# A change to a kernel

A Trainium2 kernel in Tile for eight cores. Each change is traced through the code before it is run; then its result is given, and at the end why.

## The inputs

From the reference program:

~~~python
kernel_name = 'mk_cond_seq_d1_seqx_r2_beb6f3'
def setup_float32(seed: int=0):
    np.random.seed(seed)
    _w = jnp.asarray
    def _rec_inputs():
        import jax
        import jax.numpy as jnp
        _rk = jax.random.key(0)
        x = 1.648e-05 + 1 * jax.random.normal(jax.random.fold_in(_rk, 1), (2, 2048, 576), jnp.float32)
        _lenS = 2048 - jax.random.randint(jax.random.fold_in(_rk, 7), (2,), 0, max(1, 2048 // 4) + 1, jnp.int32)
        _lenS2 = 2048 - jax.random.randint(jax.random.fold_in(_rk, 8), (2,), 0, max(1, 2048 // 4) + 1, jnp.int32)
        cond_1152 = 0.00914911 + 1.00357 * jax.random.normal(jax.random.fold_in(_rk, 11), (2, 576), jnp.float32)
        return (x, cond_1152)
    x, cond_1152 = _rec_inputs()
    def _L0_cond_setup():
        import jax, jax.numpy as jnp
        import numpy as np
        HID = 576
        HEADS = 16
        HD = HID // HEADS
        MLP = int(HID * 4.0)
        def _ln(x, eps, gamma=None, beta=None):
            mu = jnp.mean(x, axis=-1, keepdims=True)
            var = jnp.mean(jnp.square(x - mu), axis=-1, keepdims=True)
            y = (x - mu) / jnp.sqrt(var + eps)
            if gamma is not None:
                y = y * gamma + beta
            return y
        key = jax.random.key(0)
        ks = jax.random.split(key, 12)
        B, N, C = (8, 512, HID)
        s = lambda k, *sh: jax.random.normal(k, sh, dtype=jnp.float32) * 0.02
        return {'x': jax.random.normal(ks[0], (B, N, C), dtype=jnp.float32), 'c': jax.random.normal(ks[1], (B, C), dtype=jnp.float32), 'w_qkv': s(ks[2], C, 3 * C), 'b_qkv': jnp.zeros((3 * C,), jnp.float32), 'w_proj': s(ks[3], C, C), 'b_proj': jnp.zeros((C,), jnp.float32), 'qn_g': jnp.ones((HD,), jnp.float32), 'qn_b': jnp.zeros((HD,), jnp.float32), 'kn_g': jnp.ones((HD,), jnp.float32), 'kn_b': jnp.zeros((HD,), jnp.float32), 'w1': s(ks[4], C, MLP), 'b1': jnp.zeros((MLP,), jnp.float32), 'w2': s(ks[5], MLP, C), 'b2': jnp.zeros((C,), jnp.float32), 'w_ada': s(ks[6], C, 6 * C), 'b_ada': jnp.zeros((6 * C,), jnp.float32)}
    _L0_cond_all = _L0_cond_setup()
    _L0_cond_in = {k: v for k, v in _L0_cond_all.items() if k in ('w_qkv', 'b_qkv', 'w_proj', 'b_proj', 'qn_g', 'qn_b', 'kn_g', 'kn_b', 'w1', 'b1', 'w2', 'b2', 'w_ada', 'b_ada')}
    del _L0_cond_all
    return {'x': x, 'cond_1152': cond_1152, 'L0_cond_w_qkv': _L0_cond_in['w_qkv'], 'L0_cond_b_qkv': _L0_cond_in['b_qkv'], 'L0_cond_w_proj': _L0_cond_in['w_proj'], 'L0_cond_b_proj': _L0_cond_in['b_proj'], 'L0_cond_qn_g': _L0_cond_in['qn_g'], 'L0_cond_qn_b': _L0_cond_in['qn_b'], 'L0_cond_kn_g': _L0_cond_in['kn_g'], 'L0_cond_kn_b': _L0_cond_in['kn_b'], 'L0_cond_w1': _L0_cond_in['w1'], 'L0_cond_b1': _L0_cond_in['b1'], 'L0_cond_w2': _L0_cond_in['w2'], 'L0_cond_b2': _L0_cond_in['b2'], 'L0_cond_w_ada': _L0_cond_in['w_ada'], 'L0_cond_b_ada': _L0_cond_in['b_ada']}
def setup_inputs():
    return {k: jnp.asarray(v).astype(jnp.bfloat16) for k, v in setup_float32(0).items()}
~~~

## The kernel

This version passes the check below.

~~~python
import contextlib
import numpy as np
import ml_dtypes
import concourse.bass as bass
import concourse.tile as tile
from concourse import mybir
BF = mybir.dt.bfloat16
F32 = mybir.dt.float32
ALU = mybir.AluOpType
ACTF = mybir.ActivationFunctionType
AX = mybir.AxisListType
ET = mybir.EngineType
PSUM = bass.MemoryType.PSUM
GROUPS = [list(range(8))]
C = 576
NT = 16
NCH = 4
CH = 512
NH = 18
SLACK = 400
LIMIT = 40.0
def input_shard_spec():
    cores = ("core_a", "core_b", "hbm")
    return {
        "x": (None, cores, None),
        "L0_cond_w_ada": (None, cores),
        "L0_cond_b_ada": (cores,),
    }
def kernel(tc, ins, outs):
    nc = tc.nc
    x, out = ins["x"], outs[0]
    cond = ins["cond_1152"]
    w_qkv, b_qkv = ins["L0_cond_w_qkv"], ins["L0_cond_b_qkv"]
    w_proj, b_proj = ins["L0_cond_w_proj"], ins["L0_cond_b_proj"]
    qn_g, qn_b, kn_g = ins["L0_cond_qn_g"], ins["L0_cond_qn_b"], ins["L0_cond_kn_g"]
    w1, b1 = ins["L0_cond_w1"], ins["L0_cond_b1"]
    w2, b2 = ins["L0_cond_w2"], ins["L0_cond_b2"]
    w_ada, b_ada = ins["L0_cond_w_ada"], ins["L0_cond_b_ada"]
    bf = ml_dtypes.bfloat16
    cm = np.zeros((128, 384), np.float32)
    cm[:, 0:128] = np.eye(128)
    cm[36, 128:192] = 1
    cm[100, 192:256] = 1
    cm[0, 256:320] = 1
    cm[1, 320:384] = 1
    d_cm = nc.inline_tensor(cm.astype(bf), name="c_mats")
    own_np = np.zeros((8, 2, 1), np.float32)
    for r in range(8):
        own_np[r, r % 2, 0] = 1
    d_own = nc.inline_tensor(own_np.astype(bf), name="c_own")
    with (
        tc.tile_pool(name="const", bufs=1) as cst,
        tc.tile_pool(name="bigp", bufs=2) as bigp,
        tc.tile_pool(name="work", bufs=2) as wk,
        tc.tile_pool(name="small", bufs=4) as sm,
        tc.tile_pool(name="pp", bufs=6) as pp,
        tc.tile_pool(name="post", bufs=1) as po,
        tc.tile_pool(name="ps_s", bufs=2, space=PSUM) as ps_s,
        tc.tile_pool(name="ps_o", bufs=1, space=PSUM) as ps_o,
        tc.tile_pool(name="ps_g", bufs=2, space=PSUM) as ps_g,
    ):
        def gtile(shape, dt=F32):
            return ps_g.tile(shape, dt, name="g", tag="g")
        def otile(i, shape=(128, CH), dt=F32):
            return ps_o.tile(list(shape), dt, name=f"o{i}", tag=f"o{i}")
        def stile(shape=(128, 2, CH), dt=F32):
            return ps_s.tile(list(shape), dt, name="s", tag="s")
        epsc = cst.tile([128, 4], F32, name="epsc")
        nc.vector.memset(epsc[:, 0:1], 1e-6)
        nc.vector.memset(epsc[:, 1:2], 1e-5)
        nc.vector.memset(epsc[:, 2:3], 0.0)
        nc.vector.memset(epsc[:, 3:4], 1.0)
        nc.scalar.preload_act_table_set("natural_log_exp_and_others")
        crow = cst.tile([2, 640], BF, name="crow")
        nc.vector.memset(crow[:, 576:640], 0.0)
        nc.scalar.dma_start(out=crow[:, 0:576], in_=cond[:, :])
        cmat = cst.tile([128, 384], BF, name="cmat")
        nc.sync.dma_start(out=cmat[:], in_=d_cm[:, :])
        ident, dsel, bsel = cmat[:, 0:128], cmat[:, 128:256], cmat[0:2, 256:384]
        xown = cst.tile([128, NCH, C], BF, name="xown")
        def load_x(g):
            for b in range(2):
                nc.sync.dma_start(out=xown[64 * b:64 * b + 64, 2 * g:2 * g + 2, :],
                                  in_=x[b, 128 * g:128 * g + 128, :].rearrange("(c t) n -> t c n", t=64))
        gv = cst.tile([1, 3, 128], BF, name="gv")
        nc.gpsimd.memset(gv[:, 0, :], 1.0)
        nc.gpsimd.memset(gv[:, 1, :], 6.0)
        nc.gpsimd.memset(gv[:, 2, :], 0.0)
        for i, v in enumerate((qn_g, kn_g, qn_b)):
            nc.gpsimd.dma_start(out=gv[:, i, :].rearrange("p (a d) -> p a d", a=2)[:, :, 0:36],
                                in_=v[:].unsqueeze(0).partition_broadcast(2).rearrange("a o d -> o a d"))
        load_x(0)
        wada = po.tile([128, 5, 432], BF, name="wada", tag="hT", bufs=2)
        nc.scalar.dma_start(out=wada[:, 0:4, :], in_=w_ada[0:512, :].rearrange("(k p) n -> p k n", p=128))
        nc.scalar.dma_start(out=wada[0:64, 4, :], in_=w_ada[512:576, :])
        nc.gpsimd.dma_start(out=wada[64:65, 4, :], in_=b_ada[:].unsqueeze(0))
        pid = nc.sync.partition_id()
        hg = pid // 2
        own = cst.tile([2, 1], BF, name="own")
        nc.sync.dma_start(out=own[:], in_=d_own[bass.ds(pid, 1), :, :].rearrange("o a b -> (o a) b"))
        wq = po.tile([128, 5, 432], BF, name="wq", tag="hT", bufs=2)
        gsl = bass.ds(hg, 1)
        wqs = w_qkv[0:512, :].rearrange("(k p) (j g n) -> p k g j n", p=128, j=3, g=4)
        def load_wq(j):
            nc.sync.dma_start(out=wq[:, 0:4, j * 144:(j + 1) * 144],
                              in_=wqs[:, :, gsl, j, :].rearrange("p k o n -> p k (o n)"))
        load_wq(0)
        load_wq(1)
        nc.sync.dma_start(out=wq[0:64, 4, :].rearrange("p (j n) -> p j n", j=3),
                          in_=w_qkv[512:576, :].rearrange("p (j g n) -> p g j n", j=3, g=4)[:, gsl].rearrange("p o j n -> p (o j) n"))
        nc.sync.dma_start(out=wq[64:65, 4, :].rearrange("p (j n) -> p j n", j=3),
                          in_=b_qkv.rearrange("(j g n) -> g j n", j=3, g=4)[gsl])
        load_wq(2)
        load_x(1)
        wproj = cst.tile([128, 8, C], BF, name="wproj")
        for r, q in ((32, 0), (32, 1)):
            nc.vector.memset(wproj[r:r + 32, 4 * q:4 * q + 4, :], 0.0)
        wps = w_proj.rearrange("(t a d) n -> a d t n", a=2, d=36)
        bpb = cst.tile([128, 2, C], BF, name="bpb")
        w1t = cst.tile([128, 5, 2304], BF, name="w1t")
        w2t = cst.tile([128, NH, C], BF, name="w2t")
        def late_loads():
            last = xT[NCH - 1]
            for w in (bpb[0:1, :, 0], w1t[0:1, :, 0], w2t[0:1, :, 0]):
                nc.vector.tensor_copy(out=w, in_=last[0:1, 0, 0, 0:1].to_broadcast([1, w.shape[-1]]))
            nc.vector.tensor_copy(out=w1t[0:65, 4, 0:1], in_=last[0:65, 0, 0, 0:1])
            for r in (32, 96):
                nc.vector.tensor_copy(out=wproj[r:r + 4, 0, 0:1], in_=last[r:r + 4, 0, 0, 0:1])
            nc.sync.dma_start(out=bpb[:, 0, :], in_=b_proj[:].partition_broadcast(128))
            nc.sync.dma_start(out=bpb[:, 1, :], in_=b2[:].partition_broadcast(128))
            for a in range(2):
                nc.sync.dma_start(out=wproj[64 * a:64 * a + 36, :, :], in_=wps[a])
            nc.sync.dma_start(out=w1t[64:65, 4, :], in_=b1[:].unsqueeze(0))
            nc.sync.dma_start(out=w1t[0:64, 4, :], in_=w1[512:576, :])
            for k in range(4):
                nc.sync.dma_start(out=w1t[:, k, :], in_=w1[128 * k:128 * k + 128, :])
            for k in range(0, NH, 6):
                nc.sync.dma_start(out=w2t[:, k:k + 6, :], in_=w2[128 * k:128 * k + 768, :].rearrange("(k p) n -> p k n", p=128))
        halfc = cst.tile([1, 1], F32, name="halfc")
        nc.gpsimd.memset(halfc[:], 0.5)
        mhalf = cst.tile([128, 8], F32, name="mhalf")
        nc.gpsimd.memset(mhalf[:], -0.5)
        xh, knq = [], []
        for i in range(2):
            t = cst.tile([128, 640], BF, name=f"xh{i}")
            nc.gpsimd.memset(t[:, 577:640], 0.0)
            nc.gpsimd.memset(t[:, 576:577], 1.0)
            xh.append(t)
        def ln_stats(src, width):
            st = sm.tile([128, 2, 6], F32, name="st")
            h = width // 2
            for i in range(2):
                nc.vector.bn_stats(out=st[:, i, :], in_=src[:, i * h:(i + 1) * h])
            mv = sm.tile([128, 2], F32, name="mv")
            nc.vector.bn_aggr(out=mv[:], in_=st[:])
            return mv
        def spin(n):
            w = stile()
            for i in range(n):
                nc.tensor.matmul(w[:, i % 2, 0:384], lhsT=ident, rhs=cmat[:], start=True, stop=True)
        KT = cst.tile([128, 2, 2048], BF, name="KT")
        V = cst.tile([128, NT, 4, 64], BF, name="V")
        nc.gpsimd.memset(V[:, :, :, 37:64], 0.0)
        nc.gpsimd.memset(V[:, :, :, 36:37], 1.0)
        kq = cst.tile([128, 4, 8, 64], BF, name="kq")
        nc.gpsimd.memset(kq[:, :, :, 37:64], 0.0)
        nc.gpsimd.memset(kq[:, :, 4:8, 36:37], 1.0)
        mine = cst.tile([2, 432], BF, name="mine")
        every = cst.tile([2, 8, 432], BF, name="every")
        ev = every[:].rearrange("p r f -> p (r f)")
        xT = [cst.tile([128, 5, 8, 64], BF, name=f"xT{c}") for c in range(NCH)]
        lnr = {}
        def ln_s(c):
            lnr[c] = ln_stats(xown[:, c, :], C), sm.tile([128, 2], F32, name="rs")
        def ln_a(c):
            mv, rs = lnr[c]
            nc.scalar.activation(rs[:, 0:1], mv[:, 1:2], ACTF.Ln, bias=epsc[:, 0:1])
            nc.scalar.activation(rs[:, 1:2], rs[:, 0:1], ACTF.Exp, scale=-0.5)
        def ln_b(c):
            mv, rs = lnr[c]
            nc.vector.tensor_scalar(xh[c % 2][:, 0:C], xown[:, c, :], mv[:, 0:1], rs[:, 1:2], ALU.subtract, ALU.mult)
        xsrc = {}
        def ln_tr(c):
            tp = otile(c % 2, (128, 5, 128), BF)
            for k in range(5):
                nc.tensor.transpose(tp[:, k, :], xh[c % 2][:, k * 128:(k + 1) * 128], ident)
            return tp
        def ln_ev(c, tp, n):
            xs = bigp.tile([128, 4, 2, 5, 64], BF, name="big", tag="big")
            for h in range(n):
                nc.scalar.copy(out=xs[:, h], in_=tp[:].rearrange("p k (b t) -> p b k t", b=2))
            xsrc[c] = xs
        def ln_rep(c, n):
            flat = xsrc[c][:].rearrange("p h b k t -> p h (b k t)")
            src = flat[:, 0:2, :] if n == 2 else flat[:, 0:1, :].to_broadcast([128, 3, 640])
            (nc.vector if n == 2 else nc.gpsimd).tensor_copy(out=flat[:, n:4, :], in_=src)
        def send_x(cc, c):
            cc.remote_dma_broadcast_einops(xT[c][:], xsrc[c][:].rearrange("p h b k t -> p (h b) k t"),
                                           remote_sem=cc.sems[c], rearrange="R p S k t -> S p k R t")
            cc.wait_inc(cc.sems[c], 16, acquire=[xT[c][:]])
        QTs = {}
        def new_qt(c):
            QTs[c] = cst.tile([128, 2, CH], BF, name=f"QT{c}")
        flag = cst.tile([1, 1], mybir.dt.int32, name="flag")
        ws = cst.tile([128, 5, 432], BF, name="ws")
        def tok(t):
            return xT[t // 4][:].rearrange("p k r t -> p k (r t)")[:, :, (t % 4) * 128:(t % 4) * 128 + 128]
        def proj_part(m, t, lo, n, ks):
            xt = tok(t)
            for k in ks:
                r = 128 if k < 4 else 65
                nc.tensor.matmul(m, lhsT=xt[0:r, k, :], rhs=ws[0:r, k, lo:lo + n], start=k == 0, stop=k == 4)
        def tr(tp, slot, lo):
            for pr in range(2):
                nc.tensor.transpose(tp[:, pr, :], slot[:, lo + 2 * pr:lo + 2 * pr + 2, :].rearrange("p a b -> p (a b)"), ident)
        exchange = contextlib.ExitStack()
        cc = exchange.enter_context(tc.collective(replica_groups=GROUPS, shared_outs=[every[:]] + [r[:] for r in xT], sems=5))
        with tc.manual_schedule(engines={ET.PE, ET.Activation, ET.DVE}):
            ct_ps = gtile([128, 5, 2], BF)
            for k in range(5):
                nc.tensor.transpose(ct_ps[:, k, :], crow[:, k * 128:(k + 1) * 128], ident[0:2, 0:2])
            spin(10)
            cneg = cst.tile([128, 10], F32, name="cneg")
            ctf = ct_ps[:].rearrange("p a b -> p (a b)")
            ce = cst.tile([128, 10], F32, name="ce")
            nc.vector.tensor_scalar(cneg[:], ctf, -1.0, 80.0, ALU.mult, ALU.min)
            nc.scalar.activation(ce[:], cneg[:], ACTF.Exp)
            nc.scalar.activation(cneg[:], ce[:], ACTF.Ln, bias=epsc[:, 3:4])
            nc.scalar.activation(ce[:], cneg[:], ACTF.Exp, scale=-1.0)
            siluT = cst.tile([128, 5, 2], BF, name="siluT")
            nc.vector.tensor_tensor(siluT[:].rearrange("p a b -> p (a b)"), ctf, ce[:], ALU.mult)
            nc.vector.memset(siluT[64:65, 4, :], 1.0)
            nc.vector.memset(wproj[96:128, 0:4, :], 0.0)
            mod_ps = gtile([2, 432])
            for k in range(5):
                n = 128 if k < 4 else 65
                nc.tensor.matmul(mod_ps[:], lhsT=siluT[0:n, k, :], rhs=wada[0:n, k, :], start=k == 0, stop=k == 4)
            ln_s(0)
            ln_a(0)
            ln_s(1)
            ln_a(1)
            ln_b(0)
            gain = cst.tile([128, 4], F32, name="gain")
            gg = cst.tile([1, 2, 36], F32, name="gg")
            gst = cst.tile([1, 4], F32, name="gst")
            gb16 = cst.tile([1, 128], BF, name="gb16")
            negm = cst.tile([128, 1], BF, name="negm")
            nc.gpsimd.tensor_tensor(gg[:, 0, :], gv[:, 0, 0:36], gv[:, 1, 0:36], ALU.mult)
            nc.gpsimd.tensor_tensor(gg[:, 1, :], gv[:, 2, 0:36], gv[:, 1, 0:36], ALU.mult)
            nc.gpsimd.tensor_tensor(gg[:, 1, :], gg[:, 1, :], gg[:, 1, :], ALU.mult)
            nc.scalar.copy(out=mine[:], in_=mod_ps[:])
            cc.remote_dma_broadcast_einops(every[:], mine[:], remote_sem=cc.sems[4], repeat="R p f -> S p R f")
            cc.wait_inc(cc.sems[4], 16, acquire=[every[:]])
            tp0 = ln_tr(0)
            wsum = cst.tile([128, 5, 8], F32, name="wsum")
            wv4 = wq[:, :, 0:288].rearrange("p k (h d) -> p k h d", d=36)
            def means(lo, hi, r):
                nc.vector.tensor_reduce(wsum[0:r, lo:hi], wv4[0:r, lo:hi], axis=AX.X, op=ALU.add)
                nc.vector.tensor_scalar_mul(wsum[0:r, lo:hi], wsum[0:r, lo:hi], 1.0 / 36.0)
            def centre(eng, k):
                r = 128 if k < 4 else 65
                eng.tensor_tensor(wv4[0:r, k], wv4[0:r, k],
                                  wsum[0:r, k, :].unsqueeze(2).to_broadcast([r, 8, 36]), ALU.subtract)
            means(0, 2, 128)
            centre(nc.gpsimd, 0)
            centre(nc.gpsimd, 1)
            xs0 = bigp.tile([128, 4, 2, 5, 64], BF, name="big", tag="big")
            xsrc[0] = xs0
            t0 = tp0[:].rearrange("p k (b t) -> p b k t", b=2)
            nc.vector.tensor_copy(out=xs0[:, 0], in_=t0)
            nc.scalar.copy(out=xs0[:, 3], in_=xs0[:, 0])
            nc.vector.tensor_copy(out=xs0[:, 1:3].rearrange("p h b k t -> p h (b k t)"),
                                  in_=xs0[:, 0].rearrange("p b k t -> p (b k t)").unsqueeze(1).to_broadcast([128, 2, 640]))
            send_x(cc, 0)
            means(2, 4, 128)
            centre(nc.gpsimd, 2)
            centre(nc.vector, 3)
            means(4, 5, 65)
            centre(nc.vector, 4)
            spin(14)
            mc_ps = gtile([128, 10])
            for j in (1, 0):
                for k in range(5):
                    lo = j * C + k * 128
                    nc.tensor.matmul(mc_ps[:, j * 5 + k:j * 5 + k + 1], lhsT=ev[:, lo:lo + 128], rhs=own[:],
                                     start=True, stop=True)
            spin(6)
            shT = cst.tile([128, 5], BF, name="shT")
            sc1 = cst.tile([128, 5], F32, name="sc1")
            nc.vector.tensor_copy(out=shT[:], in_=mc_ps[:, 0:5])
            nc.vector.memset(shT[64:65, 4:5], 1.0)
            nc.vector.tensor_scalar_add(sc1[:], mc_ps[:, 5:10], 1.0)
            cst_ps = gtile([128, 432])
            for k in (0, 1, 3, 4, 2):
                n = 128 if k < 4 else 65
                nc.tensor.matmul(cst_ps[64:65, :], lhsT=shT[0:n, k:k + 1], rhs=wq[0:n, k, :], start=k == 0, stop=k == 2)
            for k in (0, 3, 1, 4, 2):
                n = 128 if k < 4 else 64
                if k in (1, 3):
                    nc.scalar.activation(ws[0:n, k, :], wq[0:n, k, :], ACTF.Copy, scale=sc1[0:n, k:k + 1])
                else:
                    nc.vector.tensor_scalar_mul(ws[0:n, k, :], wq[0:n, k, :], sc1[0:n, k:k + 1])
            nc.vector.tensor_reduce(gst[:, 0:1], gg[:, 0, :], axis=AX.X, op=ALU.max, apply_absolute_value=True)
            nc.vector.tensor_reduce(gst[:, 1:2], gg[:, 1, :], axis=AX.X, op=ALU.add)
            nc.gpsimd.tensor_tensor(gst[:, 2:3], gst[:, 1:2], halfc[:], ALU.pow)
            nc.vector.tensor_copy(out=ws[64:65, 4, :], in_=cst_ps[64:65, :])
            ln_b(1)
            ln_s(2)
            g_ps = gtile([128, 4])
            for i in range(3):
                nc.tensor.matmul(g_ps[:, i:i + 1], lhsT=gv[:, i, :], rhs=gv[:, 0, 40:41], start=True, stop=True)
            nc.vector.tensor_copy(out=gain[:, 2:4], in_=g_ps[:, 1:3])
            nc.vector.tensor_scalar(gain[:, 0:1], g_ps[:, 0:1], gain[:, 2:3], 1.0 / 6.0, ALU.mult, ALU.mult)
            nc.vector.tensor_scalar(gain[:, 1:2], gain[:, 3:4], gain[:, 2:3], 1.0 / 6.0, ALU.mult, ALU.mult)
            sps = [stile((128, 2, 512)) for u in range(2)]
            for t in range(2):
                proj_part(sps[0][:, t, 0:288], t, 0, 288, range(5))
            tp1 = ln_tr(1)
            for t in range(2, 4):
                proj_part(sps[1][:, t % 2, 0:288], t, 0, 288, range(5))
            new_qt(0)
            ss, sq = [], []
            def square(u):
                sq.append(wk.tile([128, 2, 288], BF, name="hsq"))
                ss.append(sm.tile([128, 2, 16], F32, name="hss"))
                nc.scalar.activation(sq[u][:], sps[u][:, :, 0:288], ACTF.Square)
            def squares(u):
                nc.vector.tensor_reduce(ss[u][:, 0, :], sq[u][:].rearrange("p i (h d) -> p (i h) d", d=36), axis=AX.X, op=ALU.add)
            def rstd(u):
                nc.scalar.activation(ss[u][:, 1, :], ss[u][:, 0, :], ACTF.Ln, bias=epsc[:, 1:2], scale=1.0 / 36.0)
                nc.scalar.activation(ss[u][:, 0, :], ss[u][:, 1, :], ACTF.Exp, scale=-0.5)
            def scaled(u):
                nc.vector.tensor_tensor(kq[:, 2 * u:2 * u + 2, :, 0:36],
                                        sps[u][:, :, 0:288].rearrange("p i (h d) -> p i h d", d=36),
                                        ss[u][:, 0, :].rearrange("p (i h) -> p i h", i=2).unsqueeze(3).to_broadcast([128, 2, 8, 36]),
                                        ALU.mult)
            def v_copy(u):
                nc.scalar.copy(out=V[:, 2 * u:2 * u + 2, :, 0:36], in_=vps[u][:].rearrange("p i (h d) -> p i h d", d=36))
            square(0)
            squares(0)
            nc.vector.tensor_scalar(gst[:, 3:4], gst[:, 0:1], -6.0, gst[:, 2:3], ALU.mult, ALU.subtract)
            nc.gpsimd.tensor_scalar(flag[:], gst[:, 3:4], -LIMIT, None, ALU.is_le)
            nc.vector.tensor_copy(out=gb16[:], in_=gst[:, 3:4].to_broadcast([1, 128]))
            ln_a(2)
            ln_ev(1, tp1, 1)
            ln_rep(1, 1)
            send_x(cc, 1)
            rstd(0)
            square(1)
            mb_ps = gtile([128, 1])
            nc.tensor.matmul(mb_ps[:], lhsT=gb16[:], rhs=gv[:, 0, 40:41], start=True, stop=True)
            vps = []
            for u in range(2):
                vps.append(gtile([128, 2, 144]))
                for i in range(2):
                    proj_part(vps[u][:, i, :], 2 * u + i, 288, 144, range(5))
            ln_b(2)
            tp2 = ln_tr(2)
            scaled(0)
            squares(1)
            nc.vector.tensor_copy(out=negm[:], in_=mb_ps[:])
            nc.vector.tensor_copy(out=kq[:, :, 0:4, 36:37], in_=negm[:].unsqueeze(1).unsqueeze(1).to_broadcast([128, 4, 4, 1]))
            v_copy(0)
            rstd(1)
            v_copy(1)
            ln_ev(2, tp2, 1)
            ln_rep(2, 1)
            send_x(cc, 2)
            scaled(1)
            wt = otile(1)
            for i in range(3):
                nc.tensor.matmul(wt[:, 0:384], lhsT=ident, rhs=cmat[:], start=True, stop=True)
            for u in range(2):
                tq = stile((128, 2, 256), BF)
                tk = gtile([128, 2, 256], BF)
                for i in range(2):
                    tr(tq[:, :, 128 * i:128 * i + 128], kq[:, 2 * u + i], 0)
                for i in range(2):
                    tr(tk[:, :, 128 * i:128 * i + 128], kq[:, 2 * u + i], 4)
                qd = QTs[0][:, :, 256 * u:256 * u + 256]
                if u == 0:
                    nc.scalar.activation(qd, tq[:], ACTF.Identity, bias=gain[:, 1:2], scale=gain[:, 0:1])
                    nc.vector.tensor_copy(out=KT[:, :, 0:256], in_=tk[:])
                else:
                    nc.vector.tensor_scalar(qd, tq[:], gain[:, 0:1], gain[:, 1:2], ALU.mult, ALU.add)
                    nc.vector.tensor_copy(out=KT[:, :, 256:512], in_=tk[:])
            ln_s(3)
            nc.gpsimd.memset(wproj[96:128, 4:8, :], 0.0)
        def x3_gen():
            ln_a(3)
            bg.act_busy(350)
            ln_b(3)
            yield 0, bg.act + 900, None
            tp = gtile([128, 5, 128], BF)
            for k in range(5):
                nc.tensor.transpose(tp[:, k, :], xh[1][:, k * 128:(k + 1) * 128], ident)
            ln_ev(3, tp, 1)
            bg.act_busy(600)
            ln_rep(3, 1)
            send_x(cc, 3)
            exchange.close()
            late_loads()
            yield 330, 0, None
        def rows_of(lo, u):
            m = gtile([128, 2, 144])
            for i in range(2):
                proj_part(m[:, i, :], 2 * u + i, lo, 144, range(5))
            sb = wk.tile([128, 8, 36], BF, name="qks", bufs=4)
            nc.vector.tensor_copy(out=sb[:].rearrange("p a b -> p (a b)"), in_=m[:].rearrange("p a b -> p (a b)"))
            sq = wk.tile([128, 8, 36], BF, name="sq")
            nc.vector.tensor_tensor(sq[:], sb[:], sb[:], ALU.mult)
            ss = sm.tile([128, 2, 8], F32, name="ss")
            nc.vector.tensor_reduce(ss[:, 0, :], sq[:], axis=AX.X, op=ALU.add)
            return sb, ss
        def to_slots(sb, rs, slot, lo):
            nc.gpsimd.tensor_tensor(kq[:, slot:slot + 2, lo:lo + 4, 0:36], sb[:].rearrange("p (i h) d -> p i h d", i=2),
                                    rs.rearrange("p (i h) -> p i h", i=2).unsqueeze(3).to_broadcast([128, 2, 4, 36]), ALU.mult)
        def tr2(slot, lo):
            tp = gtile([128, 2, 256], BF)
            for i in range(2):
                tr(tp[:, :, 128 * i:128 * i + 128], kq[:, slot + i], lo)
            return tp
        def kv_chain(lo, hi):
            rows, done = {}, {}
            for u in range(lo, hi + 1):
                if u < hi:
                    rows[u] = rows_of(144, u)
                    done[u] = yield 740, 0, None
                if u > lo:
                    yield 0, done[u - 1] + 2000, None
                    sb, ss = rows[u - 1]
                    nc.scalar.activation(ss[:, 1, :], ss[:, 0, :], ACTF.Ln, bias=epsc[:, 1:2], scale=1.0 / 36.0)
                    nc.scalar.activation(ss[:, 0, :], ss[:, 1, :], ACTF.Exp, scale=-0.5)
                    bg.act_busy(350)
                    ready = bg.act + 1200
                    to_slots(sb, ss[:, 0, :], 2 * (u % 2), 4)
                if u < hi:
                    m = gtile([128, 2, 144])
                    for i in range(2):
                        proj_part(m[:, i, :], 2 * u + i, 288, 144, range(5))
                    nc.vector.tensor_copy(out=V[:, 2 * u:2 * u + 2, :, 0:36], in_=m[:].rearrange("p i (h d) -> p i h d", d=36))
                    yield 740, 0, None
                if u > lo:
                    yield 0, ready, None
                    tp = tr2(2 * (u % 2), 4)
                    nc.vector.tensor_copy(out=KT[:, :, 256 * (u - 1):256 * u], in_=tp[:])
                    bg.marks.add(("kv", 2 * u - 2))
                    yield 270, 0, ("kv", 2 * u - 1)
        def q_gen(c):
            new_qt(c)
            rows = []
            for j in range(2):
                sb, ss = rows_of(0, 2 * c + j)
                rows.append((sb, ss))
                done = yield 740, 0, None
            yield 0, done + 2000, None
            for j in range(2):
                sb, ss = rows[j]
                nc.scalar.activation(ss[:, 1, :], ss[:, 0, :], ACTF.Ln, bias=epsc[:, 1:2], scale=1.0 / 36.0)
                nc.scalar.activation(ss[:, 0, :], ss[:, 1, :], ACTF.Exp, scale=-0.5)
                bg.act_busy(350)
                to_slots(sb, ss[:, 0, :], 2 * j, 0)
            ready = bg.act + 2400
            for j in range(2):
                yield 0, ready, None
                tp = tr2(2 * j, 0)
                nc.vector.tensor_scalar(QTs[c][:, :, 256 * j:256 * j + 256], tp[:], gain[:, 0:1], gain[:, 1:2], ALU.mult, ALU.add)
                yield 270, 0, ("q", c) if j else None
        def att_s(c, pr, k):
            s = stile()
            qt = QTs[c]
            for h in range(2):
                for a in range(2):
                    nc.tensor.matmul(s[64 * h:64 * h + 64, a, :],
                                     lhsT=KT[64 * a:64 * a + 64, pr, k * 128 + 64 * h:k * 128 + 64 * h + 64],
                                     rhs=qt[64 * a:64 * a + 64, pr, :], start=True, stop=True)
            p = pp.tile([128, 2, CH], BF, name="p")
            nc.scalar.activation(p[:], s[:], ACTF.Exp)
            return p
        def att_pv(o, pr, k, p, first, last):
            for h in range(2):
                for a in range(2):
                    nc.tensor.matmul(o[h][64 * a:64 * a + 64, :], lhsT=V[64 * h:64 * h + 64, k, 2 * pr + a, :],
                                     rhs=p[64 * h:64 * h + 64, a, :], start=first, stop=last, skip_group_check=True)
        oacc = [po.tile([128, CH], F32, name=f"oacc{i}") for i in range(2)]
        def flush(o, pr, first, last):
            acc = oacc[pr]
            if first:
                nc.vector.tensor_copy(out=acc[:], in_=o[0][:])
            else:
                nc.vector.tensor_tensor(acc[:], acc[:], o[0][:], ALU.add)
            if not last:
                nc.vector.tensor_tensor(acc[:], acc[:], o[1][:], ALU.add)
                return None
            ob = po.tile([128, CH], BF, name="ob", bufs=2)
            nc.vector.tensor_tensor(ob[:], acc[:], o[1][:], ALU.add)
            return ob
        def now():
            return bg.pe
        def end_gen(ob, pr, asrc, c):
            den = gtile([128, 4, 2])
            for q in range(4):
                nc.tensor.matmul(den[:, q, :], lhsT=ob[:, 128 * q:128 * q + 128], rhs=dsel[:, 0:128:64], start=True, stop=True)
            rec = sm.tile([128, 4, 2], F32, name="rec")
            nc.vector.reciprocal(rec[:], den)
            rb = po.tile([128, 4, 2, 64], BF, name="rb", bufs=2)
            eng = nc.vector if c == NCH - 1 and pr == 1 else nc.gpsimd
            eng.tensor_copy(out=rb[:], in_=rec[:].unsqueeze(3).to_broadcast([128, 4, 2, 64]))
            yield 250, now() + 1800, None
            bc = gtile([128, 512])
            for q in range(4):
                nc.tensor.matmul(bc[:, 128 * q:128 * q + 128], lhsT=rb[:, q].rearrange("p a d -> p (a d)"),
                                 rhs=ident, start=True, stop=True)
            for h in range(2):
                sl = slice(256 * h, 256 * h + 256)
                nc.vector.tensor_tensor(asrc[:, 4 * h:4 * h + 4, pr, :], ob[:, sl].rearrange("p (j t) -> p j t", t=64),
                                        bc[:, sl].rearrange("p (j t) -> p j t", t=64), ALU.mult)
            yield 260, 0, None
            if pr == 1:
                bg.add(a2a_gen(c, asrc), 0)
                if c < NCH - 1:
                    bg.add(post(c), 4500, chain="P")
        G = {}
        def mod_gen():
            for name, idx, add1 in (("g1", 2, 0), ("sh2", 3, 0), ("sc2", 4, 1), ("g2", 5, 0)):
                g = cst.tile([128, C], BF, name=name)
                for h in range(2):
                    m = gtile([128, 288])
                    nc.tensor.matmul(m[:], lhsT=bsel, rhs=ev[:, idx * C + h * 288:idx * C + (h + 1) * 288], start=True, stop=True)
                    if add1:
                        nc.vector.tensor_scalar_add(g[:, h * 288:(h + 1) * 288], m[:], 1.0)
                    else:
                        nc.vector.tensor_copy(out=g[:, h * 288:(h + 1) * 288], in_=m[:])
                    yield 150, now() + 900, None
                G[name] = g
            nc.gpsimd.tensor_tensor(bpb[:, 0, :], bpb[:, 0, :], G["g1"][:], ALU.mult)
            nc.gpsimd.tensor_tensor(bpb[:, 1, :], bpb[:, 1, :], G["g2"][:], ALU.mult)
            yield 0, now() + 0, None
        recvs = {}
        def a2a_gen(c, asrc):
            recv = po.tile([128, 2, 8, 64], BF, name="recv", bufs=2)
            with tc.collective(replica_groups=GROUPS, shared_outs=[recv[:]], sems=1) as cc:
                cc.remote_dma_broadcast_einops(recv[:], asrc[:], remote_sem=cc.sems[0], rearrange="R p S a t -> S p a R t")
                cc.wait_inc(cc.sems[0], 16, acquire=[recv[:]])
            recvs[c] = recv
            yield 0, 0, ("a2a", c)
        def post(c, tail=False):
            recv = recvs[c]
            x1 = po.tile([128, C], F32, name="x1", bufs=2)
            nc.gpsimd.tensor_tensor(x1[:], xown[:, c, :], bpb[:, 0, :], ALU.add)
            for h in range(2):
                sl = slice(h * 288, (h + 1) * 288)
                m = otile(h, (128, 288)) if tail else gtile([128, 288])
                i = 0
                for r in range(4):
                    for pr in range(2):
                        nc.tensor.matmul(m[:], lhsT=recv[:, pr, 2 * r:2 * r + 2, :].rearrange("p b t -> p (b t)"),
                                         rhs=wproj[:, r * 2 + pr, sl], start=i == 0, stop=i == 7)
                        i += 1
                    if r < 3:
                        yield 280, 0, OPEN
                y = wk.tile([128, 288], F32, name="y")
                nc.vector.tensor_tensor(y[:], m[:], G["g1"][:, sl], ALU.mult)
                nc.vector.tensor_tensor(x1[:, sl], y[:], x1[:, sl], ALU.add)
                yield 280, 0, None
            mv = ln_stats(x1, C)
            rs = sm.tile([128, 2], F32, name="rs2")
            xn = wk.tile([128, C], BF, name="xn")
            if tail:
                nc.scalar.activation(rs[:, 0:1], mv[:, 1:2], ACTF.Ln, bias=epsc[:, 0:1])
                nc.scalar.activation(rs[:, 1:2], rs[:, 0:1], ACTF.Exp, scale=-0.5)
            else:
                nc.gpsimd.tensor_scalar_add(rs[:, 0:1], mv[:, 1:2], 1e-6)
                nc.gpsimd.tensor_tensor(rs[:, 1:2], rs[:, 0:1], mhalf[:, 0:1], ALU.pow)
            nc.vector.scalar_tensor_tensor(xn[:], x1[:], mv[:, 0:1], G["sc2"][:], ALU.subtract, ALU.mult)
            xp = xh[c % 2]
            nc.vector.scalar_tensor_tensor(xp[:, 0:C], xn[:], rs[:, 1:2], G["sh2"][:], ALU.mult, ALU.add)
            nc.gpsimd.tensor_tensor(x1[:], x1[:], bpb[:, 1, :], ALU.add)
            yield 0, now() + (3800 if tail else 4800), None
            x2T = po.tile([128, 5, 128], BF, name="x2T", bufs=2)
            tp = gtile([128, 5, 128], BF)
            for k in range(5):
                nc.tensor.transpose(tp[:, k, :], xp[:, k * 128:(k + 1) * 128], ident)
            nc.vector.tensor_copy(out=x2T[:], in_=tp[:])
            yield 300, now() + 900, None
            def w1_mm(dst, g):
                for k in range(5):
                    r = 128 if k < 4 else 65
                    nc.tensor.matmul(dst, lhsT=w1t[0:r, k, g * 128:(g + 1) * 128], rhs=x2T[0:r, k, :],
                                     start=k == 0, stop=k == 4)
            hT = po.tile([128, NH, 128], BF, name="hT", tag="hT", bufs=2)
            if tail:
                for lo in range(0, NH, 8):
                    hi = min(lo + 8, NH)
                    sp = stile((128, 8, 128))
                    for g in range(lo, hi):
                        w1_mm(sp[:, g - lo, :], g)
                    nc.scalar.activation(hT[:, lo:hi, :], sp[:, 0:hi - lo, :], ACTF.Gelu)
                    yield 0, now() + 0, None
            else:
                hpre = hT
                for g in range(0, NH, 3):
                    m = gtile([128, 3, 128])
                    for i in range(3):
                        w1_mm(m[:, i, :], g + i)
                        if i < 2:
                            yield 310, 0, OPEN
                    nc.vector.tensor_copy(out=hpre[:, g:g + 3, :], in_=m[:])
                    yield 310, 0, None
                yield 0, now() + (700 if bg.last else 1800), None
                nc.scalar.activation(hT[:], hpre[:], ACTF.Gelu)
                nc.scalar.preload_act_table_set("natural_log_exp_and_others")
                bg.act_busy(4600)
                yield 0, now() + (2200 if bg.last else 3600), None
            ot = po.tile([128, C], BF, name="ot", bufs=2)
            gath = bigp.tile([128, 2, 8, 288], BF, name="big", tag="big")
            ov = out.rearrange("b (r c t) (h n) -> b c h t r n", r=8, c=NCH, h=2)
            def gather(h, n):
                g = gath[:, h:h + n]
                src = ot[:, h * 288:(h + n) * 288].rearrange("p (h f) -> p h f", h=n)
                with tc.collective(replica_groups=GROUPS, shared_outs=[g], sems=1, stream=f"g{h}") as cc:
                    for i in range(n):
                        cc.remote_dma_broadcast_einops(g[:, i], src[:, i], remote_sem=cc.sems[0], repeat="R p f -> S p R f")
                    cc.wait_inc(cc.sems[0], 16 * n, acquire=[g])
                for i in range(h, h + n):
                    for b in range(2):
                        nc.sync.dma_start(out=ov[b, c, i], in_=gath[64 * b:64 * b + 64, i])
            for h in range(2):
                sl = slice(h * 288, (h + 1) * 288)
                m = otile(h, (128, 288)) if tail else gtile([128, 288])
                for k in range(NH):
                    nc.tensor.matmul(m[:], lhsT=hT[:, k, :], rhs=w2t[:, k, sl], start=k == 0, stop=k == NH - 1)
                    if k % 2 == 1 and k < NH - 1:
                        yield 280, 0, OPEN
                y = wk.tile([128, 288], F32, name="y")
                nc.vector.tensor_tensor(y[:], m[:], G["g2"][:, sl], ALU.mult)
                nc.vector.tensor_tensor(ot[:, sl], y[:], x1[:, sl], ALU.add)
                if tail:
                    gather(h, 1)
                yield 280, 0, None
            if not tail:
                gather(0, 2)
            yield 0, now() + 0, None
        T_S, T_EXP, T_MODE, T_SEM = 265, 905, 108, 180
        OPEN = "open"
        class Bg:
            def __init__(self):
                self.q = []
                self.pe = self.act = self.s_free = 0.0
                self.ends = [0.0, 0.0]
                self.mode = 64
                self.last = False
                self.marks = set()
            def add(self, gen, delay=0, front=False, chain=None):
                e = [gen, self.pe + delay, None, chain, False]
                at = sum(q[3] == "E" for q in self.q) if front else len(self.q)
                self.q.insert(at, e)
            def heads(self):
                seen = []
                held = any(e[4] for e in self.q)
                for e in self.q:
                    if e[3] is None or seen.count(e[3]) < (2 if e[3] == "P" else 1):
                        if e[4] or not held or e[3] in (None, "E", "T"):
                            yield e
                    seen.append(e[3])
            def act_busy(self, t):
                self.act = max(self.act, self.pe) + t
            def attn(self, start):
                if self.mode != 64:
                    self.pe += T_MODE
                    self.mode = 64
                self.pe = max(self.pe, start) + T_S
            def one(self, e):
                before = self.pe
                try:
                    cost, ready, mark = e[0].send(e[2])
                except StopIteration:
                    self.q.remove(e)
                    return
                if cost:
                    if self.mode != 128:
                        self.pe += T_MODE
                        self.mode = 128
                    self.pe += cost
                e[1] = max(ready, 0)
                e[2] = self.pe
                e[4] = mark == OPEN
                if mark:
                    self.marks.add(mark)
            def fill(self, limit):
                while True:
                    e = next((e for e in self.heads() if e[1] <= self.pe + 50), None)
                    if e is None or self.pe + 280 + (T_MODE if self.mode == 64 else 0) > limit:
                        return
                    self.one(e)
            def toward(self, mark, budget=700):
                stop = self.pe + budget
                while mark not in self.marks and self.pe < stop:
                    e = next((e for e in self.heads() if e[1] <= self.pe + 50), None)
                    if e is None:
                        return
                    self.one(e)
            def until(self, mark):
                while mark not in self.marks:
                    e = next((e for e in self.heads() if e[1] <= self.pe + 50), None)
                    if e is None:
                        e = min(self.heads(), key=lambda e: e[1])
                        self.pe = max(self.pe, e[1])
                    self.one(e)
            def drain(self):
                while self.q:
                    e = next((e for e in self.heads() if e[1] <= self.pe + 50), None)
                    if e is None:
                        e = min(self.heads(), key=lambda e: e[1])
                        n = int((e[1] - self.pe - 400) / 200)
                        if n > 0:
                            spin(n)
                        self.pe = max(self.pe, e[1])
                    self.one(e)
        bg = None
        def attend(redo):
            nonlocal bg
            bg = Bg()
            with tc.manual_schedule(engines={ET.PE, ET.Activation}):
                if not redo:
                    bg.add(x3_gen(), 900, chain="X")
                    bg.add(kv_chain(2, NT // 2), chain="A")
                    for c in range(1, NCH):
                        bg.add(q_gen(c), chain="Q")
                    bg.add(mod_gen(), chain="A")
                for t in range(NT if redo else 4):
                    bg.marks.add(("kv", t))
                for c in range(NCH if redo else 1):
                    bg.marks.add(("q", c))
                pend = []
                flush_at = [0.0]
                def pv_ready():
                    o, pr, k, p, first, last, done, e = pend[0]
                    return max(e + T_SEM, flush_at[0] if first else 0)
                def pv_one():
                    if pend[0][4]:
                        pend[0][0].extend([otile(0), otile(1)])
                    start = pv_ready()
                    o, pr, k, p, first, last, done, e = pend.pop(0)
                    att_pv(o, pr, k, p, first, last)
                    bg.attn(start)
                    if last:
                        flush_at[0] = bg.pe + 1900
                        done()
                step = 0
                for c in range(NCH):
                    asrc = po.tile([128, 8, 2, 64], BF, name="asrc", bufs=2)
                    segs = [(pr, 4 * i, 4 * i + 4) for i in range(4) for pr in range(2)] if c == 0 else [(0, 0, 16), (1, 0, 16)]
                    for pr, lo, hi in segs:
                        o = []
                        for k in range(lo, hi):
                            bg.until(("kv", k))
                            bg.until(("q", c))
                            bg.attn(bg.ends[-2] + T_SEM)
                            p = att_s(c, pr, k)
                            bg.act = max(bg.act, bg.pe + T_SEM) + T_EXP
                            bg.ends.append(bg.act)
                            def done(o=o, pr=pr, lo=lo, hi=hi, c=c, asrc=asrc):
                                ob = flush(o, pr, lo == 0, hi == NT)
                                if ob is not None:
                                    bg.add(end_gen(ob, pr, asrc, c), 1900, front=True, chain="E")
                            pend.append((o, pr, k, p, k == lo, k == hi - 1, done, bg.act))
                            if c == 0 and not redo:
                                bg.toward(("kv", min(NT - 1, 4 + step // 2)))
                            step += 1
                            for _ in range(2):
                                if len(pend) >= 5 or (len(pend) >= 3 and pv_ready() <= bg.pe + 300):
                                    pv_one()
                            if k % 2:
                                bg.fill(bg.act - T_SEM - T_S - T_MODE + SLACK)
                while pend:
                    pv_one()
                bg.last = True
                bg.until(("a2a", NCH - 1))
                bg.add(post(NCH - 1, tail=True), 4200, front=True, chain="T")
                bg.drain()
        def true_max():
            keep = cst.tile([128, 1], F32, name="keep")
            nc.vector.tensor_tensor(keep[:], dsel[:, 0:1], dsel[:, 64:65], ALU.add)
            nc.vector.tensor_scalar(keep[:], keep[:], -1.0, 1.0, ALU.mult, ALU.add)
            for c in range(NCH):
                nc.vector.memset(kq[:, :, 0:4, 0:36], 0.0)
                for j in range(4):
                    sl = slice(128 * j, 128 * j + 128)
                    mx = sm.tile([128, 2, 4], F32, name="mx")
                    for h in range(4):
                        pr, r = h // 2, slice(64 * (h % 2), 64 * (h % 2) + 64)
                        for i in range(2):
                            s = stile()
                            for e in range(2):
                                lo = 1024 * i + 512 * e
                                nc.tensor.matmul(s[:, e, :], lhsT=QTs[c][r, pr, sl], rhs=KT[r, pr, lo:lo + 512],
                                                 start=True, stop=True)
                            nc.vector.tensor_reduce(mx[:, i, h:h + 1], s[:], axis=AX.XY, op=ALU.max)
                    nc.vector.tensor_tensor(mx[:, 0, :], mx[:, 0, :], mx[:, 1, :], ALU.max)
                    nc.vector.tensor_scalar(kq[:, j, 0:4, 36], mx[:, 0, :], -1.0, negm[:], ALU.mult, ALU.add)
                    tp = gtile([128, 2, 128], BF)
                    tr(tp, kq[:, j], 0)
                    nc.vector.scalar_tensor_tensor(QTs[c][:, :, sl], QTs[c][:, :, sl], keep[:], tp[:], ALU.mult, ALU.add)
        attend(False)
        unsafe = nc.values_load(flag[0:1, 0:1])
        with tc.If(unsafe > 0):
            true_max()
            attend(True)
~~~

## The check

Each version is built for the chip and then run in the instruction-level simulator with its race detector on. The run must end, and the outputs must be finite and agree with the reference within bounds. A version can fail by a data race, a semaphore race, a deadlock, NaN or inf, wrong values, a read of memory that it has not written, or a refusal by the build. The simulator fills memory that was never written with NaN and refuses most reads of bytes that still belong to an earlier tile. Tile gives a tile its slot at its first write; tiles of one tag take their slots in the order in which the code first writes them, while other ready work may be reordered; a deadlock over slots is found when the kernel is built.

## Change 1, to the kernel above

~~~diff
--- before.py
+++ after.py
@@ -516,7 +516,9 @@
                 nc.vector.tensor_tensor(asrc[:, 4 * h:4 * h + 4, pr, :], ob[:, sl].rearrange("p (j t) -> p j t", t=64),
                                         bc[:, sl].rearrange("p (j t) -> p j t", t=64), ALU.mult)
             yield 260, 0, None
-            if pr == 1:
+            if c == NCH - 1:
+                bg.add(a2a_gen(c, asrc, pr), 0)
+            elif pr == 1:
                 bg.add(a2a_gen(c, asrc), 0)
                 if c < NCH - 1:
                     bg.add(post(c), 4500, chain="P")
@@ -537,28 +539,47 @@
             nc.gpsimd.tensor_tensor(bpb[:, 1, :], bpb[:, 1, :], G["g2"][:], ALU.mult)
             yield 0, now() + 0, None
         recvs = {}
-        def a2a_gen(c, asrc):
-            recv = po.tile([128, 2, 8, 64], BF, name="recv", bufs=2)
-            with tc.collective(replica_groups=GROUPS, shared_outs=[recv[:]], sems=1) as cc:
-                cc.remote_dma_broadcast_einops(recv[:], asrc[:], remote_sem=cc.sems[0], rearrange="R p S a t -> S p a R t")
-                cc.wait_inc(cc.sems[0], 16, acquire=[recv[:]])
-            recvs[c] = recv
-            yield 0, 0, ("a2a", c)
+        def a2a_gen(c, asrc, pr=None):
+            if c not in recvs:
+                recvs[c] = po.tile([128, 2, 8, 64], BF, name="recv", bufs=2)
+            dst, src = recvs[c][:], asrc[:]
+            pat = "R p S a t -> S p a R t"
+            if pr is not None:
+                dst, src, pat = dst[:, pr], src[:, :, pr, :], "R p S t -> S p R t"
+            with tc.collective(replica_groups=GROUPS, shared_outs=[dst], sems=1, stream=f"a{pr}") as cc:
+                cc.remote_dma_broadcast_einops(dst, src, remote_sem=cc.sems[0], rearrange=pat)
+                cc.wait_inc(cc.sems[0], 16, acquire=[dst])
+            yield 0, 0, ("a2a", c, pr)
         def post(c, tail=False):
             recv = recvs[c]
             x1 = po.tile([128, C], F32, name="x1", bufs=2)
             nc.gpsimd.tensor_tensor(x1[:], xown[:, c, :], bpb[:, 0, :], ALU.add)
+            def proj_mm(m, sl, r, pr, first, last):
+                nc.tensor.matmul(m[:], lhsT=recv[:, pr, 2 * r:2 * r + 2, :].rearrange("p b t -> p (b t)"),
+                                 rhs=wproj[:, r * 2 + pr, sl], start=first, stop=last)
+            halves = [slice(h * 288, (h + 1) * 288) for h in range(2)]
+            if tail:
+                ms = [otile(h, (128, 288)) for h in range(2)]
+                for h in range(2):
+                    for r in range(4):
+                        proj_mm(ms[h], halves[h], r, 0, r == 0, False)
+                    yield 560, 0, None
+                while ("a2a", c, 1) not in bg.marks:
+                    yield 0, now() + 200, None
+                yield 0, now() + 4000, None
             for h in range(2):
-                sl = slice(h * 288, (h + 1) * 288)
-                m = otile(h, (128, 288)) if tail else gtile([128, 288])
-                i = 0
-                for r in range(4):
-                    for pr in range(2):
-                        nc.tensor.matmul(m[:], lhsT=recv[:, pr, 2 * r:2 * r + 2, :].rearrange("p b t -> p (b t)"),
-                                         rhs=wproj[:, r * 2 + pr, sl], start=i == 0, stop=i == 7)
-                        i += 1
-                    if r < 3:
-                        yield 280, 0, OPEN
+                sl = halves[h]
+                if tail:
+                    m = ms[h]
+                    for r in range(4):
+                        proj_mm(m, sl, r, 1, False, r == 3)
+                else:
+                    m = gtile([128, 288])
+                    for r in range(4):
+                        for pr in range(2):
+                            proj_mm(m, sl, r, pr, r + pr == 0, r + pr == 4)
+                        if r < 3:
+                            yield 280, 0, OPEN
                 y = wk.tile([128, 288], F32, name="y")
                 nc.vector.tensor_tensor(y[:], m[:], G["g1"][:, sl], ALU.mult)
                 nc.vector.tensor_tensor(x1[:, sl], y[:], x1[:, sl], ALU.add)
@@ -581,7 +602,8 @@
             tp = gtile([128, 5, 128], BF)
             for k in range(5):
                 nc.tensor.transpose(tp[:, k, :], xp[:, k * 128:(k + 1) * 128], ident)
-            nc.vector.tensor_copy(out=x2T[:], in_=tp[:])
+            for lo, hi in ((0, 2), (2, 5)) if tail else ((0, 5),):
+                nc.vector.tensor_copy(out=x2T[:, lo:hi, :], in_=tp[:, lo:hi, :])
             yield 300, now() + 900, None
             def w1_mm(dst, g):
                 for k in range(5):
@@ -624,7 +646,8 @@
                     cc.wait_inc(cc.sems[0], 16 * n, acquire=[g])
                 for i in range(h, h + n):
                     for b in range(2):
-                        nc.sync.dma_start(out=ov[b, c, i], in_=gath[64 * b:64 * b + 64, i])
+                        q = nc.scalar if bg.last and b else nc.sync
+                        q.dma_start(out=ov[b, c, i], in_=gath[64 * b:64 * b + 64, i])
             for h in range(2):
                 sl = slice(h * 288, (h + 1) * 288)
                 m = otile(h, (128, 288)) if tail else gtile([128, 288])
@@ -776,8 +799,8 @@
                 while pend:
                     pv_one()
                 bg.last = True
-                bg.until(("a2a", NCH - 1))
-                bg.add(post(NCH - 1, tail=True), 4200, front=True, chain="T")
+            with tc.manual_schedule(engines={ET.PE, ET.Activation, ET.DVE}):
+                bg.add(post(NCH - 1, tail=True), 2600, front=True, chain="T")
                 bg.drain()
         def true_max():
             keep = cst.tile([128, 1], F32, name="keep")
~~~

### Trace

1. The diff by hunk.
 - `end_gen`: for c = 3, each of pr = 0 and 1 adds `a2a_gen(c, asrc, pr)`. For c < 3 the path is as before.
 - `a2a_gen`: `recvs[c]` is allocated only `if c not in recvs` (pool `po`, name `recv`, bufs=2). The exchange may be per pr with stream `a{pr}`, and the mark becomes `("a2a", c, pr)`.
 - `post`: in the tail, `otile(0)` and `otile(1)` take four pr = 0 matmuls each, then poll the mark `("a2a", c, 1)`, then take four pr = 1 matmuls.
 - The `x2T` copy is split 0:2 and 2:5 in the tail.
 - In `gather`, the b = 1 output DMA moves to the scalar queue when `bg.last`.
 - `attend`: the `until` on the a2a mark goes. The tail post is added at delay 2600 inside a second manual block that includes DVE.

2. Per-pr exchange shapes. `recvs[c][:]` is [128, 2, 8, 64], so `dst[:, pr]` is [128, 8, 64]. `asrc` is [128, 8, 2, 64], so `src[:, :, pr, :]` is [128, 8, 64]. The pattern `"R p S t -> S p R t"` has S = 8 on the source and R = 8 on the destination. This is the old pattern with `a` fixed. One send adds to `cc.sems[0]`, and `cc.wait_inc(cc.sems[0], 16, acquire=[dst])` waits for that one. The two halves cover disjoint bytes of recv, and the shapes close.

3. Does the pr = 0 send read `asrc` bytes that pr = 1 writes? `end_gen` writes `asrc[:, 4*h:4*h+4, pr, :]`, so pr = 0 and pr = 1 are disjoint columns. The send for pr = 0 is emitted after both h multiplies for pr = 0. The data it carries is complete.

4. Matmul flags. For c < 3, `r + pr == 0` is true only at (0,0), and `r + pr == 4` only at (3,1), since r ≤ 3 and pr ≤ 1. In the tail, the start is at r = 0 of pr = 0, and the stop at r = 3 of pr = 1. Each half has its own [128, 288] fp32 tile of 1152 bytes in tag o0 or o1, hence its own bank. The Trainium skill's PSUM page says a first_mm clears the written bits of its whole bank on the 32-partition quadrants the matmul writes. While the tail group is open, interleaved work uses `gtile` and `stile`, which are other tiles, so the bits survive. The eight products per half are the same set as before.

5. Can the tail start before `recvs[3]` exists, or poll for ever? `end_gen` for (3, pr 0) enters at the front during the sixteen steps of pr = 1, and its a2a generator carries chain None. By the end of attention, `end_gen` for pr = 1 is queued with delay 1900 ahead of the tail at 2600. The polling yield is `0, now() + 200`. `drain` then picks another ready entry or advances `bg.pe`, so the mark `("a2a", 3, 1)` is reached after finite steps. Nothing else in the printed code waits on the old two-part mark, whose `until` is removed.

6. Split copy and DMA queue. 0:2 and 2:5 together cover all five of `x2T`. The scalar queue may issue a plain DMA, which is HWDGE by the Trainium skill's DMA page. The DMA reads `gath` after the gather's wait, through Tile's dependencies. Both hunks hold.

7. The recv slots, attend by attend. `recvs = {}` is set once in `kernel`, outside `attend`. In `attend(False)` the dict is empty:
 - c = 0 allocates tile R0;
 - c = 1 allocates R1;
 - c = 2 allocates R2;
 - c = 3, pr = 0 allocates R3, and pr = 1 finds it.

 All four share one tag with bufs=2. R2's first write therefore needs R0 or R1 released, and R3's needs one more release.

8. What ends the life of R0? The release of a tile depends on all its accessors. In `attend(False)` these are the exchange that fills it and the matmuls of `post(0)`. The question is whether another accessor appears later.

 The last lines of the kernel are `with tc.If(unsafe > 0):`, `true_max()`, `attend(True)`. The body of that block is traced at build whatever the value of `flag`. In `attend(True)`, `bg = Bg()` renews the queue and the marks, but nothing empties `recvs`. At c = 0 of the redo, `end_gen` adds `a2a_gen(0, asrc)`. There `if c not in recvs` is false, because key 0 still holds R0. So `dst` is R0, and the redo's collective writes R0 and its `post(0)` reads it. The same holds for R1, R2 and R3.

9. Was this so in the earlier code? It ran `recv = po.tile(...)` on every call and then `recvs[c] = recv`. The redo therefore got four fresh tiles, R4 to R7, each following its predecessor through the two slots. The guard removes that renewal. The dicts `QTs` and `G`, which also outlive an attend, differ: `QTs[c]` and `G[name]` hold tiles of pool `cst` with a distinct name each and bufs=1, so they need no rotation.

10. Following the slots with the new accessors.
 - R0 takes slot 0 at its first write and R1 takes slot 1.
 - R0's last accessor is now `post(0)` of the redo, and R1's is `post(1)` of the redo.
 - R2's first write, in `attend(False)` at c = 2, needs a slot. Neither can be freed before the redo's instructions.
 - The redo sits in an If block, scheduled as one unit after the first attend, and it depends on that attend through `oacc` and `kq`. `post(2)` in the first attend also reads R2 on PE, and the redo's collective at c = 2 writes R2 again, which places that read before the redo.

 So R2 waits for R0 or R1, those wait for the redo, and the redo waits behind R2's readers. The cycle does not depend on data or on the flag.

11. Could this surface as an access to another tile's bytes instead? That would need R0's slot handed to R2 while R0 still has accesses ahead. Releases depend on every accessor, so the slot is not handed over, and the stall over slots is met first, at build time.

12. Weighing. The exchanges, matmul flags, polling loop, copy split and queue change all close. The retained `recvs` entries hold both slots of tag `recv` across the redo while the first attend needs four tiles. That is certain on every schedule. The forecast is a deadlock found when the kernel is built.

Verdict before the run: it deadlocks (chance of passing: 5 in 100).

### Result

The version deadlocked.

~~~text
concourse.bass_interp.DeadlockException: Deadlock detected!
Tile recv_2588 (needed by I-2589, InstRemoteDMABroadcastHostgenTriggerAnt from kernel.py::549) is waiting for a slot of tag 'recv' (without tag= or offset=, a tile's tag is its name) of pool 'post' (bufs=2); all of that tag's slots are held by recv_1419, recv_1981.
Tile x1_3113 (needed by I-3114, InstTensorTensor from kernel.py::556) is waiting for a slot of tag 'x1' (without tag= or offset=, a tile's tag is its name) of pool 'post' (bufs=2); all of that tag's slots are held by x1_2032, x1_2639.
If the tiles on a line above must be live at the same time, raise bufs= for their tag or give some of them another tag.
Core 0, ins I-2591, InstRemoteDMABroadcastHostgenTriggerAnt from kernel.py::550 deadlocked waiting for instruction I-2589, InstRemoteDMABroadcastHostgenTriggerAnt from kernel.py::549 to complete in instruction I-2591
Core 0, ins I-2592, InstRemoteWaitInc from kernel.py::551 deadlocked waiting for instruction I-2589, InstRemoteDMABroadcastHostgenTriggerAnt from kernel.py::549 to complete in instruction I-2592
Core 0, ins I-2592, InstRemoteWaitInc from kernel.py::551 deadlocked waiting for instruction I-2591, InstRemoteDMABroadcastHostgenTriggerAnt from kernel.py::550 to complete in instruction I-2592
Core 0, ins I-2642, InstMatmult from kernel.py::558 deadlocked waiting for instruction I-2591, InstRemoteDMABroadcastHostgenTriggerAnt from kernel.py::550 to complete in instruction I-2642
Core 0, ins I-2642, InstMatmult from kernel.py::558 deadlocked waiting for instruction I-2592, InstRemoteWaitInc from kernel.py::551 to complete in instruction I-2642
Core 0, ins I-2643, InstMatmult from kernel.py::558 deadlocked waiting for instruction I-2591, InstRemoteDMABroadcastHostgenTriggerAnt from kernel.py::550 to complete in instruction I-2643
Core 0, ins I-2643, InstMatmult from kernel.py::558 deadlocked waiting for instruction I-2592, InstRemoteWaitInc from kernel.py::551 to complete in instruction I-2643
[cut]
~~~

## Trying a fix

Steps 8 to 10 found this: recv_1419 and recv_1981 are the first attend's c = 0 and 1 tiles, and recv_2588 is c = 2's. x1_3113 queues behind it. A repair needs fresh tiles per attend, so `recvs` is emptied; c = 3 then needs its entry before the tail.

~~~diff
--- before.py
+++ after.py
@@ -745,4 +745,5 @@
             nonlocal bg
             bg = Bg()
+            recvs.clear()
             with tc.manual_schedule(engines={ET.PE, ET.Activation}):
                 if not redo:
@@ -800,4 +801,5 @@
                     pv_one()
                 bg.last = True
+                bg.until(("a2a", NCH - 1, 0))
             with tc.manual_schedule(engines={ET.PE, ET.Activation, ET.DVE}):
                 bg.add(post(NCH - 1, tail=True), 2600, front=True, chain="T")
~~~

Clearing gives each attend four new recv tiles, whose last readers lie in the same attend, so two slots rotate. The stale entry could have hidden a missing `recvs[3]` in the redo; the added `until` on the pr = 0 mark settles that and does nothing when it is already set. The polling for pr = 1 stays. Left over are risks the deadlock may have hidden: DVE in manual order, the early tail and the new streams. Chance of passing: 77 in 100.

The patched version passed the check.

The run confirms that emptying `recvs` per attend, together with the added `until`, removes the deadlock; it does not separate the two, and the patched version was not run on a chip. The patch cures the fault and keeps every hunk of the change. The `until` gives up only a tail start ahead of the pr = 0 exchange. That "x1_3113 queues behind it" was an inference; the pass with the `x1` slots unchanged supports it. No printed line makes `post(1)` finish before the tail takes its `x1`, so that place still rests on the modelled times.

## Why change 1 failed

The rule, from the statement of the check and the Tile description, is that tiles of one tag share `bufs` slots and a tile's release depends on all its accessors, those in an If arm included. Before the change `recv = po.tile(...)` ran on every call, so no pass could become an accessor of an earlier pass's tile, and two slots were enough.

On a chip. The build stops while the instructions are being ordered, so no program exists and nothing reaches a chip.

The trace in hindsight. The forecast was right. Step 8 decided it, by asking who touches R0 after `post(0)`, and step 10 named the third tile as the first to stall. The result settles step 11's doubt: the stall is met, not an access to another tile's bytes. The trace did not foresee the `x1` line of the message; its step 5 tested the tail's polling but not the `x1` slots. The patched version passes with those slots as they were, which fits a consequence of the first stall, though its `until` ran with it. The tail, in chain T, is still not held back by the limit of two open posts in chain P. Step 5 also left open whether `recvs[3]` exists when the tail starts, which the patched version makes sure of.

To carry over. When a change replaces a tile allocated per call by one cached in a dictionary, check every later pass that calls the same code, an If arm included: a surviving key makes that pass an accessor of the old tile and holds its slot until then.
